# A change to a kernel

A Trainium2 kernel in raw Bass. Each change is traced through the code before it is run; then its result is given, and at the end why.

## The inputs

The reference program's inputs, by name, type and shape:

~~~text
x: float32 [1250, 512]
src: int32 [20000]
dst: int32 [20000]
edge_weight: float32 [20000]
L0_gnn_W1: float32 [512, 512]
L0_gnn_b1: float32 [512]
L0_gnn_W2: float32 [512, 512]
L0_gnn_b2: float32 [512]
L0_gnn_W_ih: float32 [1536, 512]
L0_gnn_W_hh: float32 [1536, 512]
L0_gnn_b_ih: float32 [1536]
L0_gnn_b_hh: float32 [1536]
L0_gnn_W_fc: float32 [512, 512]
L0_gnn_b_fc: float32 [512]
L1_gnn_W1: float32 [512, 512]
L1_gnn_b1: float32 [512]
L1_gnn_gamma: float32 [512]
L1_gnn_beta: float32 [512]
L1_gnn_W2: float32 [512, 512]
L1_gnn_b2: float32 [512]
L2_gnn_gate_W: float32 [512, 4]
L2_gnn_gate_b: float32 [4]
L2_gnn_Wl: float32 [4, 2, 512, 512]
L2_gnn_bl: float32 [4, 2, 512]
L2_gnn_Wr: float32 [4, 2, 512, 512]
L3_gnn_W: float32 [512, 512]
~~~

## The kernel

This version passes the check below. Parts that the changes do not touch are left out, as marked.

~~~python
from contextlib import ExitStack
import concourse.bass as bass
from concourse import mybir
ACT = mybir.ActivationFunctionType
ALU = mybir.AluOpType
AX = mybir.AxisListType
F32 = mybir.dt.float32
F16 = mybir.dt.float16
BF16 = mybir.dt.bfloat16
I32 = mybir.dt.int32
N, D, E = 1250, 512, 20000
P = 128
NP, NT = 125, 10
KT = D // P
EP, ET = 125, 160
EH = ET // 2
WD = 25
NW = N // WD
NCH = [(0, 417), (417, 834), (834, 1250)]
NE = 4
LN_EPS = 1e-5
HS = 4096.0
ROUND = 1.5 * 2.0 ** 24
XS = 2.0 ** 10
US = 2.0 ** -15
EXACT = 2048.0
L2_STEPS = 35
WSLOT = KT * D
HOT = 1254
COPIES = 16
def layout(nc, io):
    ctx = ExitStack()
    with ctx:
        def sb(name, shape, dt=F32):
            return ctx.enter_context(nc.sbuf_tensor(name, shape, dt))
        def sem(name):
            return ctx.enter_context(nc.semaphore(name))
        adj = sb("adj", [P, NT * N])
        big = sb("big", [P, (N + 1) * 12])
        xr = sb("xr", [P, NT, D])
        r1 = sb("r1", [P, KT, N])
        r2 = sb("r2", [P, KT, N])
        hn = sb("hn", [P, NT, D])
        ws = sb("ws", [P, 2 * WSLOT])
        psum = ctx.enter_context(nc.psum_tensor("psum", [P, 8, 512], F32))
# ... lines 46 to 54 left out
        fc_bias = r2_f[:, 4400:4400 + D]
        def weight(ap):
            return ap.rearrange("p (k n) -> p k n", k=KT)
        def wslot(i):
            return weight(ws[:, i * WSLOT:(i + 1) * WSLOT])
        w_fc = weight(hn_f[:, 0:WSLOT])
        whh = [r2_f[:, 0:WSLOT], r2_f[:, WSLOT:2 * WSLOT], hn_f[:, WSLOT:2 * WSLOT]]
        whh16 = [a.bitcast(F16).rearrange("p (a k n) -> p a k n", a=2, k=KT) for a in whh]
        at = 4 * WSLOT
        agg_x = [a.bitcast(F16).rearrange("p (a n) -> p a n", a=2) for a in
                 (big[:, tail:tail + N], big[:, tail + N:tail + 2 * N], adj[:, at:at + N], adj[:, at + N:at + 2 * N])]
        l2_bias = adj[:, at + 2 * N:at + 2 * N + D]
        at += 2 * N + D
        l2_tmp = [adj[0:NP, at + i * D:at + (i + 1) * D] for i in range(2)]
        layer1_f32 = [adj[:, at + i * D:at + (i + 1) * D] for i in range(2)]
        l2w16 = [adj[:, i * WSLOT:(i + 1) * WSLOT].bitcast(F16).rearrange("p (a k n) -> p a k n", a=2, k=KT) for i in range(4)]
        cnt16 = big[:, 0:NT * N].bitcast(F16).rearrange("p (t a n) -> p t a n", t=NT, a=2)
        rows16 = hn_f.bitcast(F16).rearrange("p (t a n) -> p t a n", t=NT, a=2)
        r1_16 = r1[:].rearrange("p k n -> p (k n)").bitcast(F16).rearrange("p (a k n) -> p a k n", a=2, k=KT)
        r2_16 = r2_f.bitcast(F16).rearrange("p (a k n) -> p a k n", a=2, k=KT)
        cnt_f32 = ws[0:NP, 0:N]
        invdeg_l2 = adj[:, 2 * WSLOT:2 * WSLOT + N]
        iota16 = r2_f[:, 0:HOT // 2].bitcast(F16)
        src_hot = r2_f[:, HOT // 2:HOT // 2 * 3].bitcast(BF16).rearrange("p (h n) -> p h n", h=2)
        dst_hot = r2_f[:, 3125:3225].bitcast(BF16).rearrange("p (h n) -> p h n", h=2)
# ... lines 80 to 94 left out
        cparts = [a.rearrange("p (t c) -> p t c", t=NT) for a in (hn_f[:, 3880:4630], r2_f[:, 3650:4400])]
        ident = sb("ident", [P, P])
        ones = sb("ones", [P, P])
        bounds = sb("bounds", [1, 4, NW], I32)
        inv_col = sb("inv_col", [P, NT])
        invdeg_col = sb("invdeg_col", [P, NT])
        bcol = sb("bcol_sb", [P, 56])
        b1c, b2c, bihc, bhhc = bcol[:, 0:4], bcol[:, 4:8], bcol[:, 8:20], bcol[:, 20:32]
        gamc, betc, blc = bcol[:, 32:36], bcol[:, 36:40], bcol[:, 40:56]
        gate_w = sb("gate_w", [P, KT, NE])
        gate_b = sb("gate_b_sb", [P, NE])
        gates = sb("gates", [P, NT, NE])
        gsel = sb("gsel", [P, NE, NT])
        gtmp = sb("gtmp", [P, 3, NT])
        stat = sb("stat", [P, 3, 6])
        mv = sb("mv", [P, 4])
        bnc = sb("bnc", [P, 2, KT])
        wmax = sb("wmax", [P, 12])
        scl = sb("scl", [P, 2])
        scw = sb("scw", [P, 2])
        pbias = sb("pbias", [P, 12])
        h16 = sb("h16", [P, 2, 2, 2, 2], F16)
        mul_rz = sb("mul_rz", [P, 6])
        mul_n = sb("mul_n", [P, 2, 8])
        sum_rz = [[psum[:, 4 * c + g, 8 * COPIES:8 * COPIES + 6] for g in range(2)] for c in range(2)]
        sum_n = [psum[:, 4 * c + 2, 8 * COPIES:8 * COPIES + 8] for c in range(2)]
        upd_mul = sb("upd_mul", [P, 2, 14])
        upd_add = sb("upd_add", [P, 2, 14])
        upd = sb("upd", [P, 2, 2, 14])
        signs = sb("signs", [P, 4])
        minus_half = sb("minus_half", [P, 1])
        ebias = sb("ebias", [P, KT])
        warm = sb("warm", [P, 1])
        agg_scale = sb("agg_scale", [P, NT])
        cnt_max = sb("cnt_max", [P, NT])
        cnt_top = sb("cnt_top", [P, 2])
        has_lo = sb("has_lo", [1, 1], I32)
        top = sb("top", [P, 6])
        esc = sb("esc", [P, 8])
        d_cnt = nc.dram_tensor("edge_counts", [NT, NP, N], F32, kind="Internal").ap()
        d_wt = nc.dram_tensor("edge_weights", [NT, NP, N], F32, kind="Internal").ap()
        d_adj = nc.dram_tensor("adj_rows", [NT, NP, N], F32, kind="Internal").ap()
        d_invdeg = nc.dram_tensor("invdeg", [P, N], F32, kind="Internal").ap()
        sems = {}
        def s(name):
            if name not in sems:
                sems[name] = sem(name)
            return sems[name]
        block = ctx.enter_context(nc.Block())
        def w_rows(dst_ap, src):
            return dst_ap, src.rearrange("(k p) n -> p k n", p=P)
        def tiles(ap):
            return ap.rearrange("t p n -> p t n")
        @block.sync
        def _(sp):
            for a, name in enumerate(("src", "dst")):
                sp.dma_start(e_int[0:EH, a], io[name].rearrange("(q h e) -> q h e", h=2, e=EP)).then_inc(s("edges_in"), 16)
            sp.dma_start(e_stage[0:EH, 2], io["edge_weight"].rearrange("(q h e) -> q h e", h=2, e=EP)).then_inc(s("edges_in"), 16)
            sp.dma_start(r1[:], io["xT"].rearrange("(k p) n -> p k n", p=P)).then_inc(s("xcols_in"), 16)
            sp.dma_start(*w_rows(wslot(0), io["W1"])).then_inc(s("w1_in"), 16)
            sp.dma_start(*w_rows(wslot(1), io["W2"])).then_inc(s("w2_in"), 16)
# ... lines 156 to 195 left out
            def l2_weights(e, layer):
                for m, name in enumerate((f"Wl{layer}", f"Wr{layer}")):
                    sp.dma_start(wslot(m), io[name][bass.ds(e, 1)].rearrange("e (k p) n -> p (e k) n", p=P)).then_inc(s(f"ew{layer}_in"), 16)
            sp.wait_ge(s("l1h2_done"), NT)
            sp.wait_ge(s("cnt_ready"), NT)
            l2_weights(0, 0)
            with sp.Fori(0, NE) as e:
                sp.wait_ge(s("ew0_split"), e + 1)
                l2_weights(e, 1)
                sp.wait_ge(s("eadd"), e * NT)
                sp.dma_start(l2_bias, io["bl1"][bass.ds(e, 1)].rearrange("e d -> (e d)").partition_broadcast(P)).then_inc(s("eb_in"), 16)
                sp.wait_ge(s("ew1_split"), e + 1)
                l2_weights(sp.snap((e + 1) % NE), 0)
# ... lines 209 to 218 left out
        def _(pool):
# ... lines 220 to 225 left out
            pool.affine_select(out=ident[:], in_=ident[:], compare_op=ALU.not_equal, fill=1.0, base=0,
                               pattern=[[-1, P]], channel_multiplier=1).then_inc(s("const"), 1)
            small = dict(allow_small_or_imprecise_dtypes=True)
            pool.iota(iota16, [[1, HOT]], base=0, channel_multiplier=0, **small).then_inc(s("const"), 1)
            pool.iota(pair_no[:, 0], [[1, EH]], base=1, channel_multiplier=0, **small).then_inc(s("const"), 1)
            pool.iota(pair_no[:, 1], [[-1, EH]], base=EH, channel_multiplier=0, **small).then_inc(s("const"), 1)
            pool.iota(w_lim, [[WD, 2]], base=0, channel_multiplier=WD, **small).then_inc(s("const"), 1)
            pool.sem_inc(s("win_weights"), 2)
            with pool.Fori(0, NW // 2) as i:
                for u in range(2):
                    w = 2 * i + u
                    c = cparts[u][0:NP]
                    pool.wait_ge(s("parts_ready"), w + 1)
                    pool.tensor_tensor(c[:, :, 0:WD], c[:, :, 0:WD], c[:, :, WD:2 * WD], ALU.add).then_inc(s("parts_half"), 1)
                    pool.wait_ge(s("parts_half"), w + 1)
                    pool.tensor_tensor(c[:, :, 0:WD], c[:, :, 0:WD], c[:, :, 2 * WD:3 * WD], ALU.add).then_inc(s("parts_sum"), 1)
                    pool.wait_ge(s("parts_sum"), w + 1)
                    pool.tensor_copy(wt_v[0:NP, :, bass.ds(w * WD, WD)], c[:, :, 0:WD]).then_inc(s("win_weights"), 1)
            pool.wait_ge(s("deg1_col"), 1)
            pool.tensor_tensor(inv_col[0:NP], inv_col[0:NP], minus_half[0:NP, 0:1].to_broadcast([NP, NT]), ALU.pow).then_inc(s("inv_col_ready"), 1)
            pool.wait_ge(s("top_part"), 1)
            pool.partition_all_reduce(wmax[:, 7:8], wmax[:, 6:7], P, bass.bass_isa.ReduceOp.max).then_inc(s("top_all"), 1)
            for c in range(2):
                pool.sem_inc(s(f"gru_kept{c}"), 2)
            with pool.Fori(0, N // 2) as i:
                for u in range(2):
                    t = 2 * i + u
                    for c in range(2):
                        pool.wait_ge(s(f"gru_upd{c}"), t + 1)
                        new, start = (a.rearrange("p (j a) -> p j a", a=7) for a in (upd[:, 1 - u, c], upd_add[:, c]))
                        pool.tensor_tensor(start[:, :, 1:3], new[:, :, 2:3].broadcast_to([P, 2, 2]), signs[:].rearrange("p (j a) -> p j a", a=2), ALU.mult).then_inc(s(f"gru_fresh{c}"), 1)
                        pool.tensor_copy(r1[:, 2 * c:2 * c + 2, bass.ds(t, 1)], upd[:, 1 - u, c, 2:14:7]).then_inc(s(f"gru_kept{c}"), 1)
            def roots(n0, n1):
                for n in range(n0, n1):
                    p = slice(0, P) if NT <= n < NT + KT else slice(0, NP)
                    pool.wait_ge(s("var"), n + 1)
                    pool.tensor_tensor(mv[p, 2:3], mv[p, 2:3], minus_half[p, 0:1], ALU.pow).then_inc(s("root"), 1)
            roots(0, 2 * NT + KT)
            pool.wait_ge(s("top_part"), 2)
            pool.partition_all_reduce(cnt_top[:, 1:2], cnt_top[:, 0:1], P, bass.bass_isa.ReduceOp.max).then_inc(s("top_all"), 1)
            pool.wait_ge(s("top_part"), 3)
            pool.partition_all_reduce(top[:, 4:5], top[:, 5:6], P, bass.bass_isa.ReduceOp.max).then_inc(s("top_all"), 1)
            for n in range(2 * NE + 1):
                pool.wait_ge(s("top_part"), n + 4)
                pool.partition_all_reduce(top[:, 3:4], top[:, 2:3], P, bass.bass_isa.ReduceOp.max).then_inc(s("top_all"), 1)
            roots(2 * NT + KT, 4 * NT + KT)
        @block.tensor
        def _(pe):
            mm = nc.tensor.matmul
            def out_rows(i, bank0, done, stored, base=0):
                if i >= 4:
                    pe.wait_ge(s(stored), base + i - 3)
                return psum[:, bank0 + i % 4]
            def rows_product(name, bank0, cols, w, base=0, before=None):
                for t in range(NT):
                    if before:
                        before(t)
                    o = out_rows(t, bank0, None, f"{name}_stored", base)
                    for k in range(KT):
                        m = mm(o[0:NP], cols[:, k, t * NP:(t + 1) * NP], w[:, k], start=(k == 0), stop=(k == KT - 1))
                    m.then_inc(s(f"{name}_done"), 1)
            def agg_cols(name, bank0, rows, mat):
                i = 0
                for f in range(KT):
                    for n0, n1 in NCH:
                        o = out_rows(i, bank0, None, f"{name}_stored")
                        for t in range(NT):
                            m = mm(o[:, 0:n1 - n0], rows[0:NP, t, f * P:(f + 1) * P], mat[0:NP, t, n0:n1],
                                   start=(t == 0), stop=(t == NT - 1))
                        m.then_inc(s(f"{name}_done"), 1)
                        i += 1
            def turn(name, t, bank0):
                pe.wait_ge(s(f"{name}_ln"), t + 1)
                if t >= 4:
                    pe.wait_ge(s(f"{name}_turned"), t - 3)
                for k in range(KT):
                    m = nc.tensor.transpose(psum[:, bank0 + t % 4, k * NP:(k + 1) * NP], xr[0:NP, t, k * P:(k + 1) * P], ident[0:NP, 0:NP])
                m.then_inc(s(f"{name}_turn"), 1)
# ... lines 304 to 339 left out
            for c, (n0, n1) in enumerate(NCH):
                for t in range(NT):
                    m = mm(psum[:, 4 + c, 0:n1 - n0], ones[0:NP], adj_v[0:NP, t, n0:n1], start=(t == 0), stop=(t == NT - 1))
                m.then_inc(s("deg"), 1)
            pe.wait_ge(s("xcols_in"), 16)
# ... lines 345 to 347 left out
            for t in range(NT):
                m = mm(psum[0:NP, 7, t:t + 1], inv_row[0:1, t * NP:(t + 1) * NP], ones[0:1, 0:1], start=True, stop=True, skip_group_check=True)
            m.then_inc(s("deg1_turn"), 1)
            def inv_everywhere(h1_tile):
                if h1_tile == 2:
                    pe.wait_ge(s("inv_col_ready"), 1)
                    for t in range(NT):
                        m = mm(psum[:, 4 + t // 4, (t % 4) * NP:(t % 4 + 1) * NP], inv_col[0:NP, t:t + 1].to_broadcast([NP, P]), ident[0:NP, 0:NP],
                               start=True, stop=True, skip_group_check=True)
                    m.then_inc(s("inv_rows"), 1)
            rows_product("h1", 0, r1, wslot(0), before=inv_everywhere)
            pe.wait_ge(s("h1_stored"), NT)
            pe.wait_ge(s("norm"), NT)
# ... lines 361 to 368 left out
                    m.then_inc(s("tr_done"), 1)
            pe.wait_ge(s("conv1_stored"), 12)
            pe.wait_ge(s("w2_in"), 16)
            rows_product("h2", 4, r2, wslot(1))
            pe.wait_ge(s("h2_stored"), NT)
            pe.wait_ge(s("tr_stored"), 3 * NT)
            agg_cols("conv2", 0, hn, adj_v)
            pe.wait_ge(s("conv2_stored"), 12)
            i = 0
            for g in range(3):
                pe.wait_ge(s(f"wih_in{g}"), 16)
                for j in range(KT):
                    for n0, n1 in NCH:
                        o = out_rows(i, 4, None, "pre_stored")
                        for k in range(KT):
                            m = mm(o[:, 0:n1 - n0], wslot(g % 2)[:, k, j * P:(j + 1) * P], r1[:, k, n0:n1], start=(k == 0), stop=(k == KT - 1))
                        m.then_inc(s("pre_done"), 1)
                        i += 1
            pe.wait_ge(s("gru_init"), 1)
            pe.wait_ge(s("whh_split"), 3)
            every = ((0, 0), (0, 1), (1, 0), (1, 1))
            def gru_gate(u, c, kc, g, pieces=every):
                for j, k in pieces:
                    at = (4 if g == 2 else 3) * j
                    for part in range(2):
                        m = mm(psum[:, 4 * c + g, 0:8 * COPIES].rearrange("p (r a) -> p r a", a=8)[:, :, at:at + 2],
                               whh16[g][:, part, 2 * kc + k, (2 * c + j) * P:(2 * c + j + 1) * P],
                               h16[:, u, kc, k].unsqueeze(1).broadcast_to([P, COPIES, 2]), start=(kc == 0 and j == 0 and k == 0 and part == 0),
                               stop=(kc == 1 and k == 1 and part == 1), skip_group_check=True)
                return m
            with pe.Fori(0, N // 2) as i:
                for u in range(2):
                    t = 2 * i + u
                    pe.wait_ge(s("gru_state0"), t + 1)
                    pe.wait_ge(s("gru_put0"), t + 1)
                    for g in range(3):
                        gru_gate(u, 0, 0, g)
                    pe.wait_ge(s("gru_put1"), 3 * t + 1)
                    gru_gate(u, 1, 0, 0)
                    pe.wait_ge(s("gru_put1"), 3 * t + 2)
                    gru_gate(u, 1, 0, 2, every[:2])
                    pe.wait_ge(s("gru_state1"), t + 1)
                    gru_gate(u, 0, 1, 0).then_inc(s("gru_r_mm0"), 1)
                    gru_gate(u, 0, 1, 1).then_inc(s("gru_z_mm0"), 1)
                    gru_gate(u, 0, 1, 2).then_inc(s("gru_n_mm0"), 1)
                    gru_gate(u, 1, 1, 0).then_inc(s("gru_r_mm1"), 1)
                    gru_gate(u, 1, 0, 2, every[2:])
                    gru_gate(u, 1, 1, 2).then_inc(s("gru_n_mm1"), 1)
                    pe.wait_ge(s("gru_put1"), 3 * t + 3)
                    gru_gate(u, 1, 0, 1)
                    gru_gate(u, 1, 1, 1).then_inc(s("gru_z_mm1"), 1)
            for c in range(2):
                pe.wait_ge(s(f"gru_kept{c}"), N + 2)
                pe.wait_ge(s(f"gru_put{c}"), (N + 1) * (1, 3)[c])
            pe.wait_ge(s("wfc_in"), 16)
            rows_product("fc", 4, r1, w_fc, before=lambda t: turn("fc", t - 3, 0) if t >= 3 else None)
            for t in range(NT - 3, NT):
                turn("fc", t, 0)
            pe.wait_ge(s("fc_turned"), NT)
            pe.wait_ge(s("l1w1_in"), 16)
            rows_product("l1h1", 4, r2, wslot(0))
            pe.wait_ge(s("l1h1_stored"), NT)
            pe.wait_ge(s("adj_in"), 16)
            agg_cols("l1agg", 0, hn, adj_v)
            pe.wait_ge(s("l1norm"), KT)
            pe.wait_ge(s("l1w2_in"), 16)
            rows_product("l1h2", 4, r1, wslot(1))
            pe.wait_ge(s("l1h2_stored"), NT)
            for d in range(NT):
# ... lines 438 to 440 left out
                for t in range(NT):
                    m = mm(o[0:NP], adj_v[0:NP, t, d * NP:(d + 1) * NP], hn[0:NP, t], start=(t == 0), stop=(t == NT - 1))
                m.then_inc(s("l1out_done"), 1)
            for t in range(NT - 3, NT):
                turn("l1out", t, 4)
            pe.wait_ge(s("l1out_turned"), NT)
            for t in range(NT):
                for k in range(KT):
                    m = mm(psum[0:NP, 0, t * NE:(t + 1) * NE], r1[:, k, t * NP:(t + 1) * NP], gate_w[:, k], start=(k == 0), stop=(k == KT - 1), skip_group_check=True)
            m.then_inc(s("logits"), 1)
            def mm_parts(o, a, b, start, stop):
                for i, (pa, pb) in enumerate(((0, 0), (0, 1), (1, 0))):
                    m = mm(o, a(pa), b(pb), start=start and i == 0, stop=stop and i == 2)
                return m
            pe.wait_ge(s("cnt_ready"), NT)
            pe.wait_ge(s("x_split"), NT)
            lo_runs = pe.value_load(has_lo[0:1, 0:1], min_val=0, max_val=1)
            def mm_counts(o, counts_left, counts, rows, start):
                def tile(t, c, start, stop):
                    for a in range(2):
                        left, right = (counts(t, c), rows(t, a)) if counts_left else (rows(t, a), counts(t, c))
                        m = mm(o, left, right, start=start and a == 0, stop=stop and a == 1)
                    return m
                for t in range(NT - 1):
                    tile(t, 0, start and t == 0, False)
                with pe.If(lo_runs):
                    for t in range(NT):
                        tile(t, 1, False, False)
                return tile(NT - 1, 0, False, True)
# ... lines 470 to 524 left out
        def _(act):
            def take_cols(name, bank0, dst, func, bias=None, base=0, bias_at=None):
                i = 0
                for f in range(KT):
                    for n0, n1 in NCH:
                        act.wait_ge(s(f"{name}_done"), base + i + 1)
                        o = psum[:, bank0 + i % 4, 0:n1 - n0]
                        to = dst[f][:, n0:n1] if isinstance(dst, list) else dst[:, f, n0:n1]
                        if func is None:
                            m = nc.scalar.copy(to, o)
                        else:
# ... lines 536 to 538 left out
            def take_rows(name, bank0, base=0):
                for t in range(NT):
                    act.wait_ge(s(f"{name}_done"), base + t + 1)
                    nc.scalar.copy(hn[0:NP, t], psum[0:NP, bank0 + t % 4]).then_inc(s(f"{name}_stored"), 1)
            def take_turned(name, bank0, to=r2):
                for t in range(NT):
                    act.wait_ge(s(f"{name}_turn"), t + 1)
                    nc.scalar.copy(to[:, :, t * NP:(t + 1) * NP], psum[:, bank0 + t % 4, 0:4 * NP].rearrange("p (k n) -> p k n", k=KT)).then_inc(s(f"{name}_turned"), 1)
            act.wait_ge(s("const"), 9)
            nc.scalar.copy(warm[:], ident[:, 0:1]).then_inc(s("warm"), 1)
            act.sem_inc(s("win_read"), 2)
            with act.Fori(0, NW // 2) as i:
                for u in range(2):
                    w = 2 * i + u
                    acc = psum[0:NP, 2 * u:2 * u + 2, 0:500].rearrange("p b (t c) -> p b t c", c=100)
                    act.wait_ge(s("win_done"), w + 1)
                    nc.scalar.copy(adj_v[0:NP, :, bass.ds(w * WD, WD)].rearrange("p (b t) c -> p b t c", b=2), acc[:, :, :, 0:WD]).then_inc(s("win_counts"), 1)
                    act.wait_ge(s("win_weights"), w + 1)
                    nc.scalar.copy(cparts[u][0:NP].rearrange("p (b t) c -> p b t c", b=2), acc[:, :, :, WD:4 * WD]).then_inc(s("parts_ready"), 1)
                    act.wait_ge(s("parts_ready"), w + 1)
                    act.sem_inc(s("win_read"), 1)
            act.wait_ge(s("win_weights"), NW + 2)
            take_rows("h1", 0)
            act.wait_ge(s("small_in"), 48)
            act.wait_ge(s("fc_bias_used"), 1)
            take_cols("conv1", 4, r2, ACT.Relu, b1c)
            take_rows("h2", 4)
            take_cols("conv2", 0, r1, ACT.Relu, b2c)
            act.wait_ge(s("gru_init"), 1)
            nc.scalar.activation(warm[:], scl[:, 1:2], ACT.Sigmoid).then_inc(s("warm"), 1)
            def put(t, c, g):
                columns = psum[:, 4 * c + 2, 3:8:4] if g == 2 else psum[:, 4 * c + g, 2:6:3]
                return nc.scalar.copy(columns, big[:, bass.ds(t * 12 + c * 6 + 2 * g, 2)])
            put(0, 0, 0)
            put(0, 0, 1)
            put(0, 0, 2).then_inc(s("gru_put0"), 1)
            for g in (0, 2, 1):
                put(0, 1, g).then_inc(s("gru_put1"), 1)
            with act.Fori(0, N // 2) as i:
                for u in range(2):
                    t = 2 * i + u
                    def gate_r(c):
                        act.wait_ge(s(f"gru_r_sum{c}"), t + 1)
                        nc.scalar.activation(mul_n[:, c, 3:8:4], sum_rz[c][0][:, 2:6:3], ACT.Sigmoid).then_inc(s(f"gru_r{c}"), 1)
                    def gate_z(c):
                        act.wait_ge(s(f"gru_z_sum{c}"), t + 1)
                        nc.scalar.activation(upd_mul[:, c, 2:14:7], sum_rz[c][1][:, 2:6:3], ACT.Sigmoid).then_inc(s(f"gru_z{c}"), 1)
                    def gate_n(c):
                        act.wait_ge(s(f"gru_n_sum{c}"), t + 1)
                        nc.scalar.activation(upd_add[:, c, 0:14:7], sum_n[c][:, 3:8:4], ACT.Tanh).then_inc(s(f"gru_n{c}"), 1)
                    gate_r(0)
                    gate_z(0)
                    put(t + 1, 0, 0)
                    gate_n(0)
                    gate_r(1)
                    put(t + 1, 0, 1)
                    put(t + 1, 0, 2).then_inc(s("gru_put0"), 1)
                    put(t + 1, 1, 0).then_inc(s("gru_put1"), 1)
                    gate_n(1)
                    gate_z(1)
                    put(t + 1, 1, 2).then_inc(s("gru_put1"), 1)
                    put(t + 1, 1, 1).then_inc(s("gru_put1"), 1)
            take_turned("fc", 0)
            take_cols("l1agg", 0, r1, None)
            for f in range(KT):
                act.wait_ge(s("bn_ready"), f + 1)
                nc.scalar.activation(r1[:, f], r1[:, f], ACT.Relu, scale=bnc[:, 0, f:f + 1], bias=bnc[:, 1, f:f + 1]).then_inc(s("l1norm"), 1)
            take_turned("l1out", 4, r1)
            act.wait_ge(s("l1out_done"), NT)
            for t in range(NT):
                act.wait_ge(s("l1out_ln"), t + 1)
                nc.scalar.activation(rows16[0:NP, t, 0], xr[0:NP, t], ACT.Copy, scale=XS).then_inc(s("x_hi"), 1)
            act.wait_ge(s("l1out_turned"), NT)
            for k in range(KT):
                nc.scalar.activation(r2_16[:, 0, k], r1[:, k], ACT.Copy, scale=XS).then_inc(s("x_hi"), 1)
            act.wait_ge(s("gate_in"), 1)
            nc.scalar.activation(gates[0:NP], gates[0:NP], ACT.Exp).then_inc(s("gate_exp"), 1)
# ... lines 616 to 622 left out
            with act.Fori(0, NE // 2) as ei:
                for u in range(2):
                    e = 2 * ei + u
                    b0, b1 = (0, 4) if u == 0 else (4, 0)
                    act.wait_ge(s("ew0_split"), e + 1)
                    nc.scalar.copy(ebias[:], blc[:, bass.ds(e * KT, KT)]).then_inc(s("ebias"), 1)
                    act.wait_ge(s("ebias"), 2 * e + 1)
                    nc.scalar.activation(ebias[:], ebias[:], ACT.Copy, scale=esc[:, 1:2]).then_inc(s("ebias"), 1)
# ... lines 631 to 653 left out
        def _(dve):
            v = nc.vector
            linked, roots = [0], [0]
            def link(ins):
                linked[0] += 1
                ins.then_inc(s("dve_link"), 1)
                dve.wait_ge(s("dve_link"), linked[0])
            def ln_rows(t, name):
                x = xr[0:NP, t]
                link(v.bn_stats(stat[0:NP, 0], x))
                link(v.bn_aggr(mv[0:NP, 0:2], stat[0:NP, 0]))
                roots[0] += 1
                v.tensor_scalar(mv[0:NP, 2:3], mv[0:NP, 1:2], LN_EPS, None, ALU.add).then_inc(s("var"), 1)
                dve.wait_ge(s("root"), roots[0])
                v.tensor_scalar(x, x, mv[0:NP, 0:1], mv[0:NP, 2:3], ALU.subtract, ALU.mult).then_inc(s(name), 1)
            dve.wait_ge(s("edges_in"), 48)
            link(v.tensor_copy(e_stage[0:EH, 0:2], e_int[0:EH]))
# ... lines 671 to 764 left out
            link(v.tensor_reduce(wmax[:, 6:7], wmax[:, 8:11], AX.X, ALU.max))
            dve.sem_inc(s("top_part"), 1)
            dve.wait_ge(s("top_all"), 1)
            link(v.tensor_scalar(wmax[:, 7:8], wmax[:, 7:8], 2.0 ** -60, None, ALU.max))
# ... lines 769 to 776 left out
            def split(g, source):
                flat = whh[g].bitcast(F16)
                hi, lo = flat[:, 0:WSLOT], flat[:, WSLOT:2 * WSLOT]
                sc = scw[:, 1:2] if g == 1 else scw[:, 0:1]
                link(v.tensor_scalar(hi, source, sc, None, ALU.mult))
                link(v.scalar_tensor_tensor(out=lo, in0=source, scalar=sc, in1=hi, op0=ALU.mult, op1=ALU.subtract))
                dve.sem_inc(s("whh_split"), 1)
            dve.wait_ge(s("h1_done"), NT)
            for g in range(2):
# ... lines 786 to 792 left out
            dve.wait_ge(s("adj_out"), 16)
            dve.wait_ge(s("invdeg_out"), 16)
            i = 0
            for g in range(3):
                for j in range(KT):
                    for n0, n1 in NCH:
                        dve.wait_ge(s("pre_done"), i + 1)
                        q = (j // 2) * 6 + g * 2 + j % 2
                        v.tensor_scalar(pi_v[:, n0:n1, q], psum[:, 4 + i % 4, 0:n1 - n0], -1.0 if g == 1 else 1.0,
                                        pbias[:, 4 * g + j:4 * g + j + 1], ALU.mult, ALU.add).then_inc(s("pre_stored"), 1)
                        i += 1
            dve.wait_ge(s("pre_stored"), 36)
            link(v.memset(h16[:], 0.0))
            link(v.memset(mul_rz[:], 1.0))
            link(v.memset(mul_rz[:, 0:6:3], 0.0))
            link(v.tensor_copy(mul_rz[:, 2:6:3], scl[:, 1:2].to_broadcast([P, 2])))
            link(v.memset(mul_n[:], 1.0))
            link(v.memset(mul_n[:, :, 0:8:4], 0.0))
            for c in range(2):
                link(v.tensor_copy(mul_n[:, c, 2:8:4], scl[:, 1:2].to_broadcast([P, 2])))
            link(v.memset(upd_mul[:], 1.0))
            link(v.memset(upd_mul[:, :, 0:14:7], 0.0))
            link(v.memset(upd_mul[:, :, 3:14:7], HS))
            link(v.memset(upd_mul[:, :, 6:14:7], 0.0))
            link(v.memset(upd_add[:], 0.0))
            link(v.memset(upd_add[:, :, 4:14:7], ROUND))
            link(v.memset(upd_add[:, :, 5:14:7], -ROUND))
            link(v.memset(signs[:], 1.0))
            link(v.memset(signs[:, 0:4:2], -1.0))
            for c in range(2):
                link(v.memset(psum[:, 4 * c:4 * c + 3, 0:8], 0.0))
                link(v.tensor_copy(psum[:, 4 * c + 2, 2:8:4], bhhc[:, 8 + 2 * c:10 + 2 * c]))
            dve.sem_inc(s("gru_init"), 1)
            for c in range(2):
                dve.sem_inc(s(f"gru_state{c}"), 1)
                dve.sem_inc(s(f"gru_fresh{c}"), 1)
            def sevens(ap):
                return ap.rearrange("p (j a) -> p j a", a=7)
            def scan_rz(t, c, g):
                dve.wait_ge(s(f"gru_{'rz'[g]}_mm{c}"), t + 1)
                v.tensor_tensor_scan(sum_rz[c][g], mul_rz[:], psum[:, 4 * c + g, 0:6], 0.0, ALU.mult, ALU.add).then_inc(s(f"gru_{'rz'[g]}_sum{c}"), 1)
            def scan_n(t, c):
                dve.wait_ge(s(f"gru_r{c}"), t + 1)
                dve.wait_ge(s(f"gru_n_mm{c}"), t + 1)
                v.tensor_tensor_scan(sum_n[c], mul_n[:, c], psum[:, 4 * c + 2, 0:8], 0.0, ALU.mult, ALU.add).then_inc(s(f"gru_n_sum{c}"), 1)
            def update(t, u, c):
                for gate in "nz" if c == 0 else "zn":
                    dve.wait_ge(s(f"gru_{gate}{c}"), t + 1)
                dve.wait_ge(s(f"gru_kept{c}"), t + 1)
                dve.wait_ge(s(f"gru_fresh{c}"), t + 1)
                v.tensor_tensor_scan(upd[:, 1 - u, c], upd_mul[:, c], upd_add[:, c], 0.0, ALU.mult, ALU.add).then_inc(s(f"gru_upd{c}"), 1)
            def new_state(t, u, c):
                dve.wait_ge(s(f"gru_upd{c}"), t + 1)
                new = sevens(upd[:, 1 - u, c])
                v.tensor_tensor(h16[:, 1 - u, c], new[:, :, 3:6:2], new[:, :, 5:7], ALU.subtract).then_inc(s(f"gru_state{c}"), 1)
            with dve.Fori(0, N // 2) as i:
                for u in range(2):
                    t = 2 * i + u
                    scan_rz(t, 0, 0)
                    scan_rz(t, 0, 1)
                    scan_n(t, 0)
                    scan_rz(t, 1, 0)
                    update(t, u, 0)
                    new_state(t, u, 0)
                    scan_n(t, 1)
                    scan_rz(t, 1, 1)
                    update(t, u, 1)
                    new_state(t, u, 1)
            for t in range(NT):
                dve.wait_ge(s("fc_done"), t + 1)
                v.tensor_tensor(xr[0:NP, t], psum[0:NP, 4 + t % 4], xr[0:NP, t], ALU.add).then_inc(s("fc_stored"), 1)
                dve.wait_ge(s("fc_stored"), t + 1)
                ln_rows(t, "fc_ln")
            dve.wait_ge(s("l1b1_in"), 16)
            for t in range(NT):
                dve.wait_ge(s("l1h1_done"), t + 1)
                v.tensor_tensor(hn[0:NP, t], psum[0:NP, 4 + t % 4], l1_bias[0:NP], ALU.add).then_inc(s("l1h1_stored"), 1)
            dve.wait_ge(s("cnt_in"), 16)
            dve.wait_ge(s("invdeg_in"), 16)
            for t in range(NT):
                link(v.tensor_reduce(cnt_max[0:NP, t:t + 1], wt_v[0:NP, t], AX.X, ALU.max))
                link(v.tensor_copy(cnt_f32, wt_v[0:NP, t]))
                link(v.tensor_copy(cnt16[0:NP, t, 0], cnt_f32))
                v.tensor_tensor(cnt16[0:NP, t, 1], cnt_f32, cnt16[0:NP, t, 0], ALU.subtract).then_inc(s("cnt_ready"), 1)
                dve.wait_ge(s("cnt_ready"), t + 1)
            link(v.memset(cnt_top[:, 0:1], 0.0))
            v.tensor_reduce(cnt_top[0:NP, 0:1], cnt_max[0:NP], AX.X, ALU.max).then_inc(s("top_part"), 1)
            for f in range(KT):
                for c, (n0, n1) in enumerate(NCH):
                    dve.wait_ge(s("l1agg_stored"), 3 * f + c + 1)
                    link(v.bn_stats(stat[:, c], r1[:, f, n0:n1]))
                link(v.bn_aggr(mv[:, 0:2], stat[:].rearrange("p a b -> p (a b)")))
                roots[0] += 1
# ... lines 886 to 888 left out
                link(v.tensor_tensor(mv[:, 3:4], mv[:, 0:1], bnc[:, 0, f:f + 1], ALU.mult))
                link(v.tensor_tensor(bnc[:, 1, f:f + 1], betc[:, f:f + 1], mv[:, 3:4], ALU.subtract))
                dve.sem_inc(s("bn_ready"), 1)
            dve.wait_ge(s("l1b2_in"), 16)
            for t in range(NT):
# ... lines 894 to 904 left out
            for t in range(NT):
                dve.wait_ge(s("x_hi"), t + 1)
                v.scalar_tensor_tensor(out=rows16[0:NP, t, 1], in0=xr[0:NP, t], scalar=XS, in1=rows16[0:NP, t, 0], op0=ALU.mult, op1=ALU.subtract).then_inc(s("x_split"), 1)
            expert, steps = [None], [0]
            def step(ins):
                if expert[0] is None:
                    link(ins)
                else:
                    steps[0] += 1
                    ins.then_inc(s("l2_link"), 1)
                    dve.wait_ge(s("l2_link"), expert[0] * L2_STEPS + steps[0])
            def power(to, of, shift):
                step(v.tensor_scalar(to.bitcast(I32), of.bitcast(I32), 0x7F800000, None, ALU.bitwise_and))
                step(v.tensor_scalar(to.bitcast(I32), to.bitcast(I32), -1.0, (shift + 2 * 127) * one, ALU.mult, ALU.add))
            def largest(layer, n_in, part):
                if part == 0:
                    dve.wait_ge(s(f"ew{layer}_in"), n_in)
                    step(v.tensor_reduce(top[:, 0:1], ws[:], AX.X, ALU.max))
                else:
                    step(v.tensor_reduce(top[:, 1:2], ws[:], AX.X, ALU.min))
                    step(v.tensor_scalar(top[:, 1:2], top[:, 1:2], -1.0, None, ALU.mult))
                    v.tensor_tensor(top[:, 2:3], top[:, 0:1], top[:, 1:2], ALU.max).then_inc(s("top_part"), 1)
# ... lines 927 to 941 left out
            def split_weight(layer, m):
                to = l2w16[2 * layer + m]
                scale = esc[:, 2 * layer:2 * layer + 1]
                step(v.tensor_scalar(to[:, 0], wslot(m), scale, None, ALU.mult))
                last = v.scalar_tensor_tensor(out=to[:, 1], in0=wslot(m), scalar=scale, in1=to[:, 0], op0=ALU.mult, op1=ALU.subtract)
                if m == 1:
                    last.then_inc(s(f"ew{layer}_split"), 1)
# ... lines 949 to 973 left out
            for k in range(KT):
                dve.wait_ge(s("x_hi"), NT + k + 1)
                v.scalar_tensor_tensor(out=r2_16[:, 1, k], in0=r1[:, k], scalar=XS, in1=r2_16[:, 0, k], op0=ALU.mult, op1=ALU.subtract).then_inc(s("x_split"), 1)
            scales(0, 4)
            def lower(i):
                f, (n0, n1) = i // 3, NCH[i % 3]
                dve.wait_ge(s("part_hi"), i + 1)
                link(v.tensor_tensor(agg_x[f][:, 1, n0:n1], layer1_f32[i % 2][:, 0:n1 - n0], agg_x[f][:, 0, n0:n1], ALU.subtract))
# ... lines 982 to 991 left out
            with dve.Fori(0, NE // 2) as ei:
                for u in range(2):
# ... lines 994 to 997 left out
                    for f in range(KT):
                        for n0, n1 in NCH:
                            dve.wait_ge(s("layer1_stored"), e * 12 + i + 1)
                            v.tensor_tensor(r1_16[:, 1, f, n0:n1], layer1_f32[i % 2][:, 0:n1 - n0], r1_16[:, 0, f, n0:n1], ALU.subtract).then_inc(s("layer1_split"), 1)
                            if i in (4, 5):
                                largest(1, e * 32 + 32, i - 4)
# ... lines 1004 to 1008 left out
                    for t in range(NT):
                        dve.wait_ge(s("part_hi"), 12 + e * 2 * NT + t + 1)
                        v.scalar_tensor_tensor(out=rows16[0:NP, t, 1], in0=psum[0:NP, b1 + t % 4], scalar=US, in1=rows16[0:NP, t, 0],
                                               op0=ALU.mult, op1=ALU.subtract).then_inc(s("u_stored"), 1)
                    dve.wait_ge(s("eb_in"), e * 16 + 16)
                    for t in range(NT):
# ... lines 1015 to 1019 left out
                        step(v.tensor_tensor(tmp, tmp, l2_bias[0:NP], ALU.add))
                        v.tensor_scalar(tmp, tmp, 0.0, gsel[0:NP, bass.ds(e, 1), t:t + 1].rearrange("p a t -> p (a t)"), ALU.max, ALU.mult).then_inc(s("eweighted"), 1)
                        dve.wait_ge(s("eweighted"), e * NT + t + 1)
                        v.tensor_tensor(xr[0:NP, t], xr[0:NP, t], tmp, ALU.add).then_inc(s("eadd"), 1)
# ... lines 1024 to 1039 left out
def kernel(**inputs):
# ... lines 1041 to 1044 left out
    def cols(x):
        return x.reshape(-1, P).T
# ... lines 1047 to 1059 left out
    io = {k[3:]: nc.dram_tensor(k, x.shape, mybir.dt.from_np(x.dtype), kind="ExternalInput").ap() for k, x in arrays.items()}
    io["out"] = nc.dram_tensor("out", (N, D), F32, kind="ExternalOutput").ap()
# ... lines 1062 to 1065 left out
~~~

## The check

Each version is built for the chip and then run in the instruction-level simulator with its race detector on. The run must end, and the outputs must be finite and agree with the reference within bounds. A version can fail by a data race, a semaphore race, a deadlock, NaN or inf, wrong values, a read of memory that it has not written, or a refusal by the build. The simulator fills memory that was never written with NaN and refuses most reads of bytes that still belong to an earlier tile. The race detector takes semaphore waits and drains, with what follows from them, as order. Queue order serves between TensorE's matmuls and transposes, except in the row-tile case below; on another engine it does not order a compute instruction's write after an earlier compute instruction's read, whatever the distance. It also counts as data races, when nothing orders them, two engines on one PSUM bank and 32-partition quadrant, reads included; two matmuls from different row tiles of one tiling mode into one bank and quadrant; and two Pool instructions in which different Q7 cores both read or both write the same 16 partitions, the cores being counted from each operand's start partition. A wait on an engine's compute instruction covers its earlier compute instructions. Most reads of SBUF or PSUM bytes last written under another tensor's name are refused, padding included.

## Change 1, to the kernel above

~~~diff
--- before.py
+++ after.py
@@ -20,7 +20,6 @@
 NE = 4
 LN_EPS = 1e-5
 HS = 4096.0
-ROUND = 1.5 * 2.0 ** 24
 XS = 2.0 ** 10
 US = 2.0 ** -15
 EXACT = 2048.0
@@ -113,14 +112,14 @@
         scl = sb("scl", [P, 2])
         scw = sb("scw", [P, 2])
         pbias = sb("pbias", [P, 12])
-        h16 = sb("h16", [P, 2, 2, 2, 2], F16)
+        h16 = sb("h16", [P, 2, 2, 16], F16)
         mul_rz = sb("mul_rz", [P, 6])
         mul_n = sb("mul_n", [P, 2, 8])
-        sum_rz = [[psum[:, 4 * c + g, 8 * COPIES:8 * COPIES + 6] for g in range(2)] for c in range(2)]
-        sum_n = [psum[:, 4 * c + 2, 8 * COPIES:8 * COPIES + 8] for c in range(2)]
-        upd_mul = sb("upd_mul", [P, 2, 14])
-        upd_add = sb("upd_add", [P, 2, 14])
-        upd = sb("upd", [P, 2, 2, 14])
+        sum_rz = sb("sum_rz", [P, 2, 2, 6])
+        sum_n = sb("sum_n", [P, 2, 8])
+        upd_mul = sb("upd_mul", [P, 2, 8])
+        upd_add = sb("upd_add", [P, 2, 8])
+        upd = sb("upd", [P, 2, 2, 8])
         signs = sb("signs", [P, 4])
         minus_half = sb("minus_half", [P, 1])
         ebias = sb("ebias", [P, KT])
@@ -251,10 +250,11 @@
                 for u in range(2):
                     t = 2 * i + u
                     for c in range(2):
+                        pool.wait_ge(s(f"gru_state{c}"), 2 * t + 3)
                         pool.wait_ge(s(f"gru_upd{c}"), t + 1)
-                        new, start = (a.rearrange("p (j a) -> p j a", a=7) for a in (upd[:, 1 - u, c], upd_add[:, c]))
+                        new, start = (a.rearrange("p (j a) -> p j a", a=4) for a in (upd[:, 1 - u, c], upd_add[:, c]))
                         pool.tensor_tensor(start[:, :, 1:3], new[:, :, 2:3].broadcast_to([P, 2, 2]), signs[:].rearrange("p (j a) -> p j a", a=2), ALU.mult).then_inc(s(f"gru_fresh{c}"), 1)
-                        pool.tensor_copy(r1[:, 2 * c:2 * c + 2, bass.ds(t, 1)], upd[:, 1 - u, c, 2:14:7]).then_inc(s(f"gru_kept{c}"), 1)
+                        pool.tensor_copy(r1[:, 2 * c:2 * c + 2, bass.ds(t, 1)], upd[:, 1 - u, c, 2:8:4]).then_inc(s(f"gru_kept{c}"), 1)
             def roots(n0, n1):
                 for n in range(n0, n1):
                     p = slice(0, P) if NT <= n < NT + KT else slice(0, NP)
@@ -387,28 +387,36 @@
             pe.wait_ge(s("gru_init"), 1)
             pe.wait_ge(s("whh_split"), 3)
             every = ((0, 0), (0, 1), (1, 0), (1, 1))
-            def gru_gate(u, c, kc, g, pieces=every):
+            def gru_gate(u, c, kc, g, pieces=every, part=None):
+                if part is None:
+                    gru_gate(u, c, kc, g, pieces, 1)
+                    return gru_gate(u, c, kc, g, pieces, 0)
                 for j, k in pieces:
                     at = (4 if g == 2 else 3) * j
-                    for part in range(2):
-                        m = mm(psum[:, 4 * c + g, 0:8 * COPIES].rearrange("p (r a) -> p r a", a=8)[:, :, at:at + 2],
-                               whh16[g][:, part, 2 * kc + k, (2 * c + j) * P:(2 * c + j + 1) * P],
-                               h16[:, u, kc, k].unsqueeze(1).broadcast_to([P, COPIES, 2]), start=(kc == 0 and j == 0 and k == 0 and part == 0),
-                               stop=(kc == 1 and k == 1 and part == 1), skip_group_check=True)
+                    places = psum[:, 4 * c + g, 0:8 * COPIES].rearrange("p (r a) -> p r a", a=8)[:, :, at:at + 2 - part]
+                    state = h16[:, u, kc, 8 * k + 6:8 * k + 8 - part]
+                    m = mm(places, whh16[g][:, part, 2 * kc + k, (2 * c + j) * P:(2 * c + j + 1) * P],
+                           state.unsqueeze(1).broadcast_to([P, COPIES, 2 - part]), start=(kc == 0 and j == 0 and k == 0 and part == 1),
+                           stop=(kc == 1 and k == 1 and part == 0), skip_group_check=True)
                 return m
             with pe.Fori(0, N // 2) as i:
                 for u in range(2):
                     t = 2 * i + u
-                    pe.wait_ge(s("gru_state0"), t + 1)
+                    pe.wait_ge(s("gru_state0"), 2 * t + 1)
                     pe.wait_ge(s("gru_put0"), t + 1)
-                    for g in range(3):
+                    gru_gate(u, 0, 0, 0, part=1)
+                    pe.wait_ge(s("gru_state0"), 2 * t + 2)
+                    gru_gate(u, 0, 0, 0, part=0)
+                    for g in (1, 2):
                         gru_gate(u, 0, 0, g)
                     pe.wait_ge(s("gru_put1"), 3 * t + 1)
                     gru_gate(u, 1, 0, 0)
                     pe.wait_ge(s("gru_put1"), 3 * t + 2)
                     gru_gate(u, 1, 0, 2, every[:2])
-                    pe.wait_ge(s("gru_state1"), t + 1)
-                    gru_gate(u, 0, 1, 0).then_inc(s("gru_r_mm0"), 1)
+                    pe.wait_ge(s("gru_state1"), 2 * t + 1)
+                    gru_gate(u, 0, 1, 0, part=1)
+                    pe.wait_ge(s("gru_state1"), 2 * t + 2)
+                    gru_gate(u, 0, 1, 0, part=0).then_inc(s("gru_r_mm0"), 1)
                     gru_gate(u, 0, 1, 1).then_inc(s("gru_z_mm0"), 1)
                     gru_gate(u, 0, 1, 2).then_inc(s("gru_n_mm0"), 1)
                     gru_gate(u, 1, 1, 0).then_inc(s("gru_r_mm1"), 1)
@@ -579,13 +587,13 @@
                     t = 2 * i + u
                     def gate_r(c):
                         act.wait_ge(s(f"gru_r_sum{c}"), t + 1)
-                        nc.scalar.activation(mul_n[:, c, 3:8:4], sum_rz[c][0][:, 2:6:3], ACT.Sigmoid).then_inc(s(f"gru_r{c}"), 1)
+                        nc.scalar.activation(mul_n[:, c, 3:8:4], sum_rz[:, c, 0, 2:6:3], ACT.Sigmoid).then_inc(s(f"gru_r{c}"), 1)
                     def gate_z(c):
                         act.wait_ge(s(f"gru_z_sum{c}"), t + 1)
-                        nc.scalar.activation(upd_mul[:, c, 2:14:7], sum_rz[c][1][:, 2:6:3], ACT.Sigmoid).then_inc(s(f"gru_z{c}"), 1)
+                        nc.scalar.activation(upd_mul[:, c, 2:8:4], sum_rz[:, c, 1, 2:6:3], ACT.Sigmoid).then_inc(s(f"gru_z{c}"), 1)
                     def gate_n(c):
                         act.wait_ge(s(f"gru_n_sum{c}"), t + 1)
-                        nc.scalar.activation(upd_add[:, c, 0:14:7], sum_n[c][:, 3:8:4], ACT.Tanh).then_inc(s(f"gru_n{c}"), 1)
+                        nc.scalar.activation(upd_add[:, c, 0:8:4], sum_n[:, c, 3:8:4], ACT.Tanh).then_inc(s(f"gru_n{c}"), 1)
                     gate_r(0)
                     gate_z(0)
                     put(t + 1, 0, 0)
@@ -811,12 +819,9 @@
             for c in range(2):
                 link(v.tensor_copy(mul_n[:, c, 2:8:4], scl[:, 1:2].to_broadcast([P, 2])))
             link(v.memset(upd_mul[:], 1.0))
-            link(v.memset(upd_mul[:, :, 0:14:7], 0.0))
-            link(v.memset(upd_mul[:, :, 3:14:7], HS))
-            link(v.memset(upd_mul[:, :, 6:14:7], 0.0))
+            link(v.memset(upd_mul[:, :, 0:8:4], 0.0))
+            link(v.memset(upd_mul[:, :, 3:8:4], HS))
             link(v.memset(upd_add[:], 0.0))
-            link(v.memset(upd_add[:, :, 4:14:7], ROUND))
-            link(v.memset(upd_add[:, :, 5:14:7], -ROUND))
             link(v.memset(signs[:], 1.0))
             link(v.memset(signs[:, 0:4:2], -1.0))
             for c in range(2):
@@ -824,27 +829,27 @@
                 link(v.tensor_copy(psum[:, 4 * c + 2, 2:8:4], bhhc[:, 8 + 2 * c:10 + 2 * c]))
             dve.sem_inc(s("gru_init"), 1)
             for c in range(2):
-                dve.sem_inc(s(f"gru_state{c}"), 1)
+                dve.sem_inc(s(f"gru_state{c}"), 2)
                 dve.sem_inc(s(f"gru_fresh{c}"), 1)
-            def sevens(ap):
-                return ap.rearrange("p (j a) -> p j a", a=7)
             def scan_rz(t, c, g):
                 dve.wait_ge(s(f"gru_{'rz'[g]}_mm{c}"), t + 1)
-                v.tensor_tensor_scan(sum_rz[c][g], mul_rz[:], psum[:, 4 * c + g, 0:6], 0.0, ALU.mult, ALU.add).then_inc(s(f"gru_{'rz'[g]}_sum{c}"), 1)
+                v.tensor_tensor_scan(sum_rz[:, c, g], mul_rz[:], psum[:, 4 * c + g, 0:6], 0.0, ALU.mult, ALU.add).then_inc(s(f"gru_{'rz'[g]}_sum{c}"), 1)
             def scan_n(t, c):
                 dve.wait_ge(s(f"gru_r{c}"), t + 1)
                 dve.wait_ge(s(f"gru_n_mm{c}"), t + 1)
-                v.tensor_tensor_scan(sum_n[c], mul_n[:, c], psum[:, 4 * c + 2, 0:8], 0.0, ALU.mult, ALU.add).then_inc(s(f"gru_n_sum{c}"), 1)
+                v.tensor_tensor_scan(sum_n[:, c], mul_n[:, c], psum[:, 4 * c + 2, 0:8], 0.0, ALU.mult, ALU.add).then_inc(s(f"gru_n_sum{c}"), 1)
             def update(t, u, c):
                 for gate in "nz" if c == 0 else "zn":
                     dve.wait_ge(s(f"gru_{gate}{c}"), t + 1)
                 dve.wait_ge(s(f"gru_kept{c}"), t + 1)
                 dve.wait_ge(s(f"gru_fresh{c}"), t + 1)
                 v.tensor_tensor_scan(upd[:, 1 - u, c], upd_mul[:, c], upd_add[:, c], 0.0, ALU.mult, ALU.add).then_inc(s(f"gru_upd{c}"), 1)
-            def new_state(t, u, c):
+            def high_part(u, c):
+                v.tensor_tensor_scan(h16[:, 1 - u, c, 0:16:2], upd_mul[:, c], upd_add[:, c], 0.0, ALU.mult, ALU.add).then_inc(s(f"gru_state{c}"), 1)
+            def low_part(t, u, c):
+                dve.wait_ge(s(f"gru_state{c}"), 2 * t + 3)
                 dve.wait_ge(s(f"gru_upd{c}"), t + 1)
-                new = sevens(upd[:, 1 - u, c])
-                v.tensor_tensor(h16[:, 1 - u, c], new[:, :, 3:6:2], new[:, :, 5:7], ALU.subtract).then_inc(s(f"gru_state{c}"), 1)
+                v.tensor_tensor(h16[:, 1 - u, c, 7:16:8], upd[:, 1 - u, c, 3:8:4], h16[:, 1 - u, c, 6:16:8], ALU.subtract).then_inc(s(f"gru_state{c}"), 1)
             with dve.Fori(0, N // 2) as i:
                 for u in range(2):
                     t = 2 * i + u
@@ -853,11 +858,13 @@
                     scan_n(t, 0)
                     scan_rz(t, 1, 0)
                     update(t, u, 0)
-                    new_state(t, u, 0)
+                    high_part(u, 0)
+                    low_part(t, u, 0)
                     scan_n(t, 1)
                     scan_rz(t, 1, 1)
                     update(t, u, 1)
-                    new_state(t, u, 1)
+                    high_part(u, 1)
+                    low_part(t, u, 1)
             for t in range(NT):
                 dve.wait_ge(s("fc_done"), t + 1)
                 v.tensor_tensor(xr[0:NP, t], psum[0:NP, 4 + t % 4], xr[0:NP, t], ALU.add).then_inc(s("fc_stored"), 1)
~~~

### Trace

1. Hunks, in order.
 - `ROUND` is deleted.
 - `h16` becomes `[P, 2, 2, 16]` F16. `sum_rz` and `sum_n` leave PSUM columns 128 and up for SBUF. `upd_mul`, `upd_add` and `upd` shrink from 14 to 8 columns.
 - Pool gains a wait on `gru_state{c}` at 2t+3; its strides go from 7 to 4.
 - PE: `gru_gate` takes `part`, low weights first; the state waits become 2t+1 and 2t+2.
 - ACT: strides and the sum tiles change.
 - DVE: fewer constants, an initial increment of 2, `high_part` and `low_part` in place of `new_state`.

2. Arithmetic of the 8-column scan. Per group of four, `upd_mul` is 0, 1, gate, HS: memset to 1.0, then `0:8:4` zero, `3:8:4` HS, and ACT writes `2:8:4`. `upd_add` is n, -h, +h, 0 (signs -1 and 1). The states are n, n-h, gate*(n-h)+h, HS*h'. Index 4 multiplies by 0, so group two restarts. Pool reads index 2 of each group, `2:8:4` = 2 and 6, which is h'. This matches the former rows 0 to 3.

3. Layout of `h16`. `h16[:, 1 - u, c, 0:16:2]` receives eight scan values at 0, 2, ..., 14, so HS*h' lands at 6 (j=0) and 14 (j=1). `low_part` writes `7:16:8` = 7 and 15 from `upd` `3:8:4` = 3 and 7, minus `6:16:8` = 6 and 14. PE reads `8 * k + 6 : 8 * k + 8 - part`: for k=0, 6:8 or 6:7; for k=1, 14:16 or 14:15. All agree. The other even places hold n, n-h and h', which PE never reads. The whole tile is memset to 0 first, so t=0 reads defined zeros.

4. Precision? HS*h' is at most about 4096, finite in F16; the high half is off by at most 1 near the top and the low half is a small fp32 difference rounded to 11 bits. The two scans see the same inputs, so the subtraction uses a matching value, provided the scan carries its state in fp32; VectorE computes in FP32 internally. The lost product is low state times low weight, about 2^-22 relative. The old ROUND grid (spacing 2 at 2^24) was no finer. Nothing of note is lost.

5. Written bits in PSUM. With `part=None`, all pieces of part 1 run first, then part 0. The start flag falls on kc=0, j=0, k=0, part=1, which is the first matmul in the bank in each case: bank 0 through explicit `part=1`, banks 1 and 2 through g in (1, 2), banks 4 and 5 through `gru_gate(u, 1, 0, 0)` and `gru_gate(u, 1, 0, 1)`, bank 6 through `every[:2]`. It clears the bank's bits and writes column `at`. Part 0 then writes `at` and `at+1`: it adds at `at`, overwrites at `at+1`. Is a mix within one matmul sound? The Trainium skill's PSUM page says a matmul without the first flag adds or overwrites element by element. For j=1 part 1 the bits are clear, so it overwrites. `every[2:]` carries no start. ACT's columns 2, 5 (or 3, 7) are not named and keep their data. The DVE scan adds columns 0 and 1, so exchanging low and high does not matter.

6. Shapes: part 1 has output `[P, 16, 1]` and moving `[P, 16, 1]`; part 0 has `[P, 16, 2]` for both. The operands are F16 and the output fp32. Starts at element 6 or 14 are 2-byte aligned.

7. Semaphore counts. `gru_state{c}` is 2 at first; step t adds high (2t+3) and low (2t+4). PE at t=0 waits 1 and 2, met at once. At t=1 it waits 3 (high of 0) and 4 (low of 0). At t=1249 it waits 2499 and 2500; the final value is 2502. `low_part` waits 2t+3 before reading the high half. All increments come from DVE, each step's pair separated by that wait, and the count 2t+3 needs every earlier one. No ambiguity arises.

8. Does PE part 1 race with `low_part`? PE may read elements 6 and 14 while DVE writes 7 and 15. These are different 2-byte elements. Interleaved columns already run unordered: Pool writes `upd_add` columns 1:3 while ACT may write column 0. The bytes are disjoint; part 0 waits for the low count.

9. Write after read on `h16`. `high_part` at t writes half 1-u, read by PE in step t-1. Before it, DVE has waited for `gru_r_mm0` and `gru_z_mm0` at t+1, incremented by PE in step t after every step t-1 matmul. For c=1 the same holds. `low_part` at t-2 reading that half is covered by DVE's own wait of 2t+1 in `low_part` at t-1.

10. Write after read on the scan inputs. `high_part` now reads `upd_add` and `upd_mul` after the update has signalled. Pool would overwrite `upd_add[1:3]` on `gru_upd` alone, but `pool.wait_ge(s(f"gru_state{c}"), 2 * t + 3)` holds it until `high_part` is complete. ACT rewrites `upd_mul` only after `gru_z_sum` of t+1 and `upd_add` column 0 after `gru_n_sum` of t+1, both later DVE instructions, whose wait covers earlier ones.

11. `upd[:, 1 - u, c]` is rewritten at t+2. `gru_kept` ≥ t+3 covers Pool's reads of step t; `low_part` of t is covered by DVE's 2t+3+2 wait at t+1. That closes it.

12. `sum_rz` and `sum_n` in SBUF. First writer is the scan, reader is ACT after `gru_*_sum`. Rewriting at t+1 comes after the update at t, which waits on `gru_n` and `gru_z`; ACT issues `gate_r` before those. PSUM in1 and SBUF in0 give one PSUM tensor input, which is legal.

13. Bank conflicts. ACT no longer reads PSUM for the gates. `put(t+1, 0, 0)` follows `gate_z(0)`, hence the scans of banks 0 and 1. PE enters bank 0 after `gru_put0` ≥ t+2 and a high count that follows scan_n of bank 2. Banks 4, 6, 5 follow the three `gru_put1` counts, each after the matching ACT gate. No bank is shared at once.

14. Deadlock? Pool waits on high of t, which waits only on DVE's queue; update of t+1 waits on Pool's t. PE's wait for 2t+2 on c=1 is met by DVE in step t-1. No cycle appears.

15. Space: the change is +96 (`h16`) +96 +64 -48 -48 -96 = +64 bytes. Large tiles make 50000+60048+20480+20000+20000+20480+16384 = 207392; the printed small ones add 3700, giving 211092 against about 212,800. Lines 46 to 54 and 80 to 94 are left out, so no total is claimed; growth is small.

16. Build: F16 output of `tensor_tensor_scan` with stride 2 is new. VectorE output to SBUF may be 2-byte. The Trainium skill does not say whether a builder check concerns a scan's F16 output with stride 2. Whether left-out lines use `ROUND` cannot be seen.

17. No fault was found. The riskiest access is the second scan's late read of `upd_add`, closed by Pool's wait on 2t+3; next is the mixed add and overwrite of part 0, closed by the element-wise bits. The forecast is a pass, with the F16 scan output as the residual doubt.

Verdict before the run: it passes the check (chance of passing: 83 in 100).

### Result

The version passed the check. It also gave the right result on a Trainium2 chip.

## Why change 1 passed

A near version failed with a data race:

~~~text
RaceCondition: Single-core race (core 0)
WRITE(upd_add) without proper synchronization with prior op READ(upd_add) which is DVE instruction #700, but this WRITE is only synchronized with DVE instructions through #699.
Prior Instruction I-6176 : DVE TensorScalarPtr out=[dt.float16@h16_set+32:[[64, 128], [2, 8]]] in=[dt.float32@upd_mul_set:[[16, 128], [1, 8]], 0, dt.float32@upd_add_set:[[16, 128], [1, 8]]] op0=AluOpType.mult reverse0=False op1=AluOpType.add reverse1=False apply_transpose=False is_tensor_scalar_addr=False is_scalar_tensor_tensor=True is_tensor_tensor_scan=True negate_second_output=False  update:S[gru_state0]++1
[cut]
~~~

From that version to this one:

~~~diff
--- before.py
+++ after.py
@@ -251,4 +251,5 @@
                     t = 2 * i + u
                     for c in range(2):
+                        pool.wait_ge(s(f"gru_state{c}"), 2 * t + 3)
                         pool.wait_ge(s(f"gru_upd{c}"), t + 1)
                         new, start = (a.rearrange("p (j a) -> p j a", a=4) for a in (upd[:, 1 - u, c], upd_add[:, c]))
~~~

The easiest place to break is the second scan. `high_part` reads `upd_add[:, c]` and `upd_mul[:, c]` again after `update` has already raised `gru_upd{c}`. Pool then overwrites `start[:, :, 1:3]`, which lies in `upd_add`. The line that holds Pool back is `pool.wait_ge(s(f"gru_state{c}"), 2 * t + 3)`. The count starts at 2 and each step adds two, so 2t+3 is reached only when `high_part` of step t completes.

The near version lacks only that wait. Its message names the prior read as DVE instruction #700: a scan into `h16` that reads `upd_add` and increments `gru_state0`, which is `high_part` for c=0. The write is ordered only through #699, likely `update` with its `gru_upd0`. The writer's own entry is cut; it is likely Pool's `tensor_tensor` into `start`, the instruction behind the missing wait.

In the kernel before the change `gru_upd` sufficed. `update` was the last reader of `upd_add` in its step, and `new_state` read only `upd`.

The deciding rule comes from the check's text and the message: a wait on a compute instruction covers it and the earlier compute instructions on its engine, not a later one. The near version on a chip: not run.

The trace in hindsight. Step 10 decided it: it names Pool's overwrite of `upd_add[1:3]` "on `gru_upd` alone" and the wait that stops it, which is the near version's race. Recounted: 2t+3 is the high half of step t, 2t+4 the low half, 2502 the end value; 211092 bytes also recomputes.

The result settles the doubts of step 16 (the strided F16 scan output builds; no left-out use of `ROUND` breaks it) and step 8's unordered access to neighbouring 2-byte elements, which the step backed partly by an analogy. It does not settle the fp32 condition in step 4: `low_part` subtracts the stored high half from `upd`, so a somewhat coarser scan into `h16` would be made up by the low half, and right values do not show how the scan carries its state. The chip's right result agrees on values but does not prove ordering. Step 15 claimed no total.

To carry over. When a change adds a second reader of a buffer after the instruction whose semaphore releases that buffer's writer on another engine, check that the writer is also ordered behind the new reader, by a wait on the new reader's own increment or on that of a later compute instruction of the reader's engine, or by a drain, with what follows from them, and recount that semaphore if it now rises twice a step.
